# A change to a kernel

A Trainium2 kernel in raw Bass. Each change is traced through the code before it is run; then its result is given, and at the end why.

## The inputs

From the reference program:

~~~python
kernel_name = 'mk_conv_preact_d2_conv_nchw256_r4_2b1e96'
~~~

The reference program's inputs, by name, type and shape:

~~~text
x: float32 [32, 64, 56, 56]
L0_conv_dw_weight: float32 [64, 1, 3, 3]
L0_conv_prelu1_a: float32 [64]
L0_conv_bn1_gamma: float32 [64]
L0_conv_bn1_beta: float32 [64]
L0_conv_bn1_mean: float32 [64]
L0_conv_bn1_var: float32 [64]
L0_conv_pw_weight: float32 [64, 64]
L0_conv_prelu2_a: float32 [64]
L0_conv_bn2_gamma: float32 [64]
L0_conv_bn2_beta: float32 [64]
L0_conv_bn2_mean: float32 [64]
L0_conv_bn2_var: float32 [64]
L1_conv_W: float32 [576, 64]
L1_conv_b: float32 [576]
~~~

## The kernel

This version passes the check below. Parts that the changes do not touch are left out, as marked.

~~~python
from contextlib import ExitStack
import concourse.bass as bass
from concourse import mybir
F32 = mybir.dt.float32
BF16 = mybir.dt.bfloat16
FP16 = mybir.dt.float16
U32 = mybir.dt.uint32
ALU = mybir.AluOpType
ACT = mybir.ActivationFunctionType
AX = mybir.AxisListType
P = 128
RING = 4
X_RING = 3
EPS = 1e-5
def preact_involution_kernel(nc, x, dw, a1, gam1, bet1, mu1, var1, pw, a2, gam2, bet2, mu2, var2, W, b, out):
    B, C, H, WD = x.shape
    KK = 9
    NPIX = H * WD
    TILES = B * C // P
    ROWS = 7
    CH = ROWS * WD
    CHUNKS = H // ROWS
    QUARTERS = CHUNKS // 2
    QP = 2 * CH
    QR = 2 * ROWS
    HP, WP = H + 2, WD + 2
    UNITS = QUARTERS * KK
    SLOTS = 3
    JOBS = CHUNKS // 2
    N_GROUP = 2 * NPIX
    BUFS = 3
    PLANES = 9
    PAIR_K = KK - 1
# ... lines 34 to 36 left out
    with ExitStack() as ctx:
        def sb(name, shape, dt):
            return ctx.enter_context(nc.sbuf_tensor(name, shape, dt))
        def sem(name):
            return ctx.enter_context(nc.semaphore(name))
        xb = sb("xb", [P, X_RING, NPIX], F32)
        signs = sb("signs", [P, 2, HP, WP], BF16)
        q = sb("q", [P, 2, HP, WP], F32)
        mirror = sb("mirror", [P, 2, QUARTERS, ROWS, WP], F32)
        unused = sb("unused", [P, NPIX], BF16)
        ab = sb("ab", [P, 2, 2, 2, CH], BF16)
        prod = sb("prod", [P, BUFS, PLANES, QP], F32)
        ob = sb("ob", [P, 2, QP], F32)
        st = sb("st", [P, RING, 29], F32)
        prm_rows = sb("prm_rows", [10, P], F32)
        prm = sb("prm", [P, 10], F32)
        ident = sb("ident", [P, P], FP16)
        ident_bf = sb("ident_bf", [P, P], BF16)
        pw_k = sb("pw_k", [P, P], BF16)
        dw_diag = sb("dw_diag", [P, KK, P], BF16)
        pw_block = sb("pw_block", [P, P], BF16)
        pw_a = sb("pw_a", [P, P], BF16)
        pw_b = sb("pw_b", [P, P], BF16)
        ident_sg = sb("ident_sg", [P, P], BF16)
        pw_a_sg = sb("pw_a_sg", [P, P], BF16)
        pw_b_sg = sb("pw_b_sg", [P, P], BF16)
        ident_f32 = sb("ident_f32", [P, P], F32)
        w_t = sb("w_t", [P, KK, C], F32)
        bias = sb("bias", [P, KK], F32)
        col = sb("col", [P, 30], F32)
        minus_half = sb("minus_half", [P, 2], F32)
        minus_k_terms = sb("minus_k_terms", [P, 1], BF16)
        dws = sb("dws", [P, KK], F32)
        RAW = KK * C + C + 2 * KK
        raw = prod[:, 0, 0, 0:RAW]
        LARGE = KK * C + KK
        w_raw, b_raw = raw[:, 0:KK * C], raw[:, KK * C:LARGE]
        pw_raw, dw_raw = raw[:, LARGE:LARGE + C], raw[:, LARGE + C:LARGE + C + KK]
        centred = prod[:, 1, 0:4, :].rearrange("p k n -> p (k n)")
        tap_ps = ctx.enter_context(nc.psum_tensor("tap_ps", [P, SLOTS, 2, 512], F32))
        dw_ps = ctx.enter_context(nc.psum_tensor("dw_ps", [P, 2, 512], F32))
        A1, GAM1, BET1, MU1, VAR1, A2, GAM2, BET2, MU2, VAR2 = range(10)
        (RS1, RS2,
         S1, SA, T1, S2, T2,
         SG, NTAU, A_SC, B_SC, A_BI, B_BI,
         HALF_T0, NEG_HALF_T0, KEEP_A, KEEP_B, STEP_A, STEP_B, W_A, W_B,
         TMP, VE1, VE2,
         SGD, NEG_D, S2_SG, NEG_K, NEG_DK, Z_BI) = range(30)
        SUM0, SH0, NM0, SQ0, SHV0, VAR0, RP0, R0, ZS, ZB, INVZ, RATIO, NEG_ZS, HALF_B = range(14)
# ... lines 86 to 91 stand in the diff
            return col[:, n:n + 2]
        def p_(n):
# ... lines 94 to 99 stand in the diff
        bias_ready, w_turned, pw_turned, k_ready, pwk_ready = sem("bias_ready"), sem("w_turned"), sem("pw_turned"), sem("k_ready"), sem("pwk_ready")
        consts_ready, w_copied = sem("consts_ready"), sem("w_copied")
        x_loaded = [sem(f"x_loaded{i}") for i in range(X_RING)]
        sum0_done, nm0_done, sq0_done, var0_done, r0_done = sem("sum0_done"), sem("nm0_done"), sem("sq0_done"), sem("var0_done"), sem("r0_done")
        signs_done, inv_z_done, ratio_done = sem("signs_done"), sem("inv_z_done"), sem("ratio_done")
# ... lines 105 to 111 stand in the diff
            sem("dw_ready"), sem("ab_done"), sem("pw_ready"), sem("relu_done"), sem("h_ready"), sem("x1_done"))
        taps_ready, prod_done = sem("taps_ready"), sem("prod_done")
        summed67, summed45, summed36, summed = sem("summed67"), sem("summed45"), sem("summed36"), sem("summed")
        folded, paired = [sem(f"folded{i}") for i in range(BUFS)], sem("paired")
        mean_added, summed67_first = sem("mean_added"), sem("summed67_first")
        stored = [sem("stored0"), sem("stored1")]
        def wait(eng, s, value):
            if value > 0:
                eng.wait_ge(s, value)
        class Tile:
            def __init__(self, n):
                self.n, self.slot, self.x_slot, self.par = n, n % RING, n % X_RING, n % 2
                self.first, self.last = n == 0, n == TILES - 1
            def count(self, per, plus=0):
                return self.n * per + plus
            def rounds(self, per=16):
                return (self.n // X_RING + 1) * per
        def tiles(place, g, delay=0):
            for n in range(TILES):
                if UNITS * n + EARLY.get(n, {}).get(place, COURSE[place]) + delay == g:
                    yield Tile(n)
        def jobs(g, delay):
            for j in range(JOBS):
                for t in tiles(f"job{j}", g, delay):
                    yield t, j
        def quarters(g, delay):
            qq, rest = divmod(g - delay, KK)
            if not rest and 0 <= qq < TILES * QUARTERS:
                yield Tile(qq // QUARTERS), qq % QUARTERS
        def taps(g):
            if 0 <= g < TILES * UNITS:
                yield Tile(g // UNITS), g % UNITS
        units = range(-2 * UNITS - 4, TILES * UNITS + 2 * UNITS)
        def quarter(t, qq):
            return t.n * QUARTERS + qq
# ... lines 147 to 158 stand in the diff
                    if u % KK != PAIR_K or on_pool(g // KK):
                        freed["tap", g] = len(freed)
                for t, qq in quarters(g, KK):
# ... lines 162 to 168 stand in the diff
                    holder[slot] = use
            return found
        slots = slots_in_turn()
        def rows3(ap):
# ... lines 173 to 186 stand in the diff
            sp.dma_start(xb[:, 0, NPIX // 2:NPIX], x_t[0, :, NPIX // 2:NPIX]).then_inc(x_loaded[0], 16)
            sp.dma_start(xb[:, 1, :], x_t[1]).then_inc(x_loaded[1], 16)
            sp.dma_start(w_raw.rearrange("p (k i) -> p k i", k=KK),
                         W.rearrange("(c k) i -> c k i", k=KK).unsqueeze(0).broadcast_to([2, C, KK, C])).then_inc(w_in, 16)
            sp.dma_start(b_raw, b.rearrange("(c k) -> c k", k=KK).unsqueeze(0).broadcast_to([2, C, KK])).then_inc(w_in, 16)
            for n in range(2, X_RING):
# ... lines 193 to 199 stand in the diff
                             ob[:, qq % 2, :]).then_inc(stored[qq % 2], 16)
            def mirror_half(t, half):
# ... lines 202 to 210 stand in the diff
            for g in units:
                for t, qq in quarters(g, OUT_DELAY + 1):
                    store(t, qq)
                for half in range(2):
                    for t in tiles(f"q{half}", g, 1):
                        if half == 0:
                            wait(sp, taps_ready, t.count(UNITS, -UNITS))
                        mirror_half(t, half)
# ... lines 219 to 221 left out
            for s in stored:
                sp.wait_ge(s, 16 * 2 * TILES)
        @block.gpsimd
        def _(pool):
            pool.memset(ident_f32[:], 0.0).then_inc(pool_set, 1)
# ... lines 227 to 232 stand in the diff
            pool.affine_select(out=ident[:], in_=ident[:], compare_op=ALU.not_equal, fill=1.0, base=0,
                               pattern=[[-1, P]], channel_multiplier=1).then_inc(ident_ready, 1)
            pool.wait_ge(var_eps_ready, 1)
            pool.tensor_tensor(col[:, RS1:RS2 + 1], col[:, VE1:VE2 + 1], minus_half[:], ALU.pow).then_inc(rs_ready, 1)
            pool.wait_ge(consts_ready, 1)
            def s_(t, n):
                return st[:, t.slot, n:n + 1]
            def rstd(t, shuf, own, other, var, var_done, power, pow_done):
                wait(pool, shuf, t.count(1, 1))
                pool.tensor_scalar(s_(t, var), s_(t, own), s_(t, other), EPS * N_GROUP, ALU.add, ALU.add).then_inc(var_done, 1)
                wait(pool, var_done, t.count(1, 1))
                pool.tensor_tensor(s_(t, power), s_(t, var), minus_half[:, 0:1], ALU.pow).then_inc(pow_done, 1)
            def rstd0(t):
                rstd(t, shuffled[1], SQ0, SHV0, VAR0, var0_done, RP0, pow0_done)
            def rstd1(t):
                rstd(t, shuffled[3], SQ1, SHV1, VARIANCE1, var1_done, RP1, pow1_done)
            def fold(t, qq):
                g = quarter(t, qq)
                wait(pool, prod_done, KK * g + 6)
                pool.dma_start(prod[:, g % BUFS, 3:6, :], prod[:, g % BUFS, 0:3, :], accum_op=ALU.add,
                               max_dma_last_dim=6 * QP).then_inc(folded[g % BUFS], 16)
            def add67(t, qq):
                g = quarter(t, qq)
                pr = planes(g)
                if on_pool(g):
# ... lines 258 to 271 stand in the diff
                pr = planes(g)
                pool.wait_ge(folded[g % BUFS], 16 * (g // BUFS + 1))
                pool.tensor_tensor(pr[4], pr[4], pr[5], ALU.add).then_inc(summed45, 1)
            def add36(t, qq):
                g = quarter(t, qq)
                pr = planes(g)
                pool.wait_ge(summed67, g + 1)
                pool.tensor_tensor(pr[3], pr[3], pr[6], ALU.add).then_inc(summed36, 1)
            def final(t, qq):
                g = quarter(t, qq)
                pr = planes(g)
                wait(pool, stored[qq % 2], t.count(16 * 2, 16 * (qq // 2)))
                pool.wait_ge(summed45, g + 1)
                pool.wait_ge(summed36, g + 1)
                pool.tensor_tensor(ob[:, qq % 2, :], pr[3], pr[4], ALU.add).then_inc(summed, 1)
            for g in units:
                for what, delay in ((fold, FOLD_DELAY), (add67, ADD67_DELAY), (add68, ADD68_DELAY), (add45, ADD45_DELAY),
                                    (add36, ADD36_DELAY), (final, OUT_DELAY)):
                    for t, qq in quarters(g, delay):
                        if not (t.last and qq == QUARTERS - 1):
                            what(t, qq)
                for t in tiles("rstd0", g):
                    rstd0(t)
                for t in tiles("rstd1", g):
                    rstd1(t)
# ... lines 297 to 310 stand in the diff
                for k in range(KK):
                    for side in range(2):
                        own = slice(side * C, side * C + C)
                        last = pe.matmul(dw_ps[own, k // 8, (k % 8) * C:(k % 8) * C + C], w_raw[own, k * C:k * C + C],
                                         ident_f32[own, own], start=True, stop=True)
                last.then_inc(w_turned, 1)
            def wait_slot(kind, number):
                before = slots[kind, number][1]
# ... lines 319 to 328 stand in the diff
                qq, k = divmod(u, KK)
                g = t.count(UNITS, u)
                slot = slots["tap", g][0]
                wait_slot("tap", g)
                if g == 0:
# ... lines 334 to 340 stand in the diff
                        first = (2 * qq + side) * ROWS + 1
# ... lines 342 to 356 stand in the diff
                        own = slice(image * C, image * C + C)
# ... lines 358 to 364 stand in the diff
                    mm.then_inc(dw_ready, 1)
# ... lines 366 to 371 stand in the diff
                for n, pw_n in enumerate((pw_a, pw_b)):
                    for chunk in range(2):
                        own = slice(chunk * C, chunk * C + C)
                        for image in range(2):
                            to = slice(image * C, image * C + C)
                            mm = pe.matmul(tap_ps[to, slot, chunk, 0:CH], pw_n[own, own], ab[own, j % 2, n, image, :],
                                           start=(n == 0), stop=(n == 1))
                mm.then_inc(pw_ready, 1)
            def add_h(t, j):
                slot = slots["job", t.count(JOBS, j)][0]
                pe.wait_ge(relu_done, t.count(JOBS, j + 1))
                for n, pw_n in enumerate((pw_a_sg, pw_b_sg)):
                    for chunk in range(2):
                        own = slice(chunk * C, chunk * C + C)
                        for image in range(2):
                            to = slice(image * C, image * C + C)
                            mm = pe.matmul(tap_ps[to, slot, chunk, 0:CH], pw_n[own, own], ab[own, j % 2, n, image, :],
                                           start=False, stop=(n == 1), skip_group_check=True)
                mm.then_inc(h_ready, 1)
            for g in units:
                if once("turn_w", g):
# ... lines 393 to 398 stand in the diff
                for t, j in jobs(g, PW_DELAY):
                    pointwise(t, j)
                for t, j in jobs(g, ADD_H_DELAY):
                    add_h(t, j)
        @block.scalar
# ... lines 404 to 410 stand in the diff
            acts(dws[:], dw_raw, ACT.Sign).then_inc(act_set, 1)
            acts(pw_block[0:C, 0:C], pw_raw[0:C, :], ACT.Sign)
            acts(pw_block[C:P, C:P], pw_raw[C:P, :], ACT.Sign).then_inc(signs_ready, 1)
            def s_(t, n):
                return st[:, t.slot, n:n + 1]
            junk = [None]
            def junk_free(done, value):
                if junk[0]:
                    act.wait_ge(*junk[0])
                junk[0] = done, value
            def conv_act(t, j):
                act.wait_ge(dw_ready, t.count(JOBS, j + 1))
# ... lines 423 to 430 stand in the diff
                bank = tap_ps[:, slot, :, 0:CH]
                acts(bank, bank, ACT.Relu, scale=c_(NEG_D), bias=c_(NEG_DK)).then_inc(relu_done, 1)
            def sum0_first(t):
                for part, ready in ((SUM0, x_first), (SUM0_B, x_loaded[0])):
                    half = slice(part // SUM0_B * NPIX // 2, (part // SUM0_B + 1) * NPIX // 2)
                    act.wait_ge(ready, 16)
                    acts(unused[:, half], xb[:, 0, half], ACT.Copy, scale=-1.0 / N_GROUP, accum_out=s_(t, part)).then_inc(sum0_half, 1)
                act.wait_ge(sum0_half, 2)
                acts(s_(t, SUM0), s_(t, SUM0), ACT.Identity, bias=s_(t, SUM0_B)).then_inc(sum0_done, 1)
                junk[0] = sum0_half, 2
            def sum0(t):
                if t.first:
                    sum0_first(t)
                    return
                act.wait_ge(x_loaded[t.x_slot], t.rounds())
                junk_free(sum0_done, t.count(1, 1))
                acts(unused[:], xb[:, t.x_slot, :], ACT.Copy, scale=-1.0 / N_GROUP, accum_out=s_(t, SUM0)).then_inc(sum0_done, 1)
            def square0(t):
                junk_free(sq0_done, t.count(1, 1))
                acts(unused[:], xb[:, t.x_slot, :], ACT.Square, bias=s_(t, NM0), accum_out=s_(t, SQ0)).then_inc(sq0_done, 1)
            def sum1(t):
                act.wait_ge(x1_done, t.count(JOBS, JOBS))
                wait(act, sum1_done, t.count(1, 0))
                acts(scaled[:], sums[:, t.par, :], ACT.Identity, scale=s_(t, NEG_ZS), bias=s_(t, HALF_B),
                     accum_out=s_(t, SUM1)).then_inc(sum1_done, 1)
            def square1(t):
                act.wait_ge(shuffled[2], t.count(1, 1))
                acts(s_(t, NM1), s_(t, SUM1), ACT.Identity, bias=s_(t, SH1)).then_inc(nm1_done, 1)
                act.wait_ge(nm1_done, t.count(2, 1))
                acts(s_(t, CEN1), s_(t, ZB), ACT.Identity, bias=s_(t, NM1)).then_inc(nm1_done, 1)
# ... lines 461 to 478 stand in the diff
                act.wait_ge(pow0_done, t.count(1, 1))
                if t.first:
                    act.wait_ge(consts_ready, 1)
                acts(s_(t, R0), s_(t, RP0), ACT.Copy, scale=float(N_GROUP) ** 0.5)
                acts(s_(t, ZS), s_(t, RP0), ACT.Copy, scale=float(N_GROUP) ** 0.5, bias=1.0).then_inc(r0_step, 1)
                act.wait_ge(r0_step, t.count(1, 1))
                acts(s_(t, ZB), s_(t, NM0), ACT.Identity, scale=s_(t, R0), bias=c_(Z_BI))
                acts(s_(t, NEG_ZS), s_(t, ZS), ACT.Copy, scale=-1.0 / N_GROUP).then_inc(r0_done, 1)
                act.wait_ge(r0_done, t.count(1, 1))
                acts(s_(t, HALF_B), s_(t, ZB), ACT.Copy, scale=-0.5 / JOBS)
            def q_pass(t):
                if t.first:
# ... lines 491 to 493 left out
                acts(s_(t, QS), s_(t, RP1), ACT.Copy, scale=float(N_GROUP) ** 0.5).then_inc(r1_step, 1)
                acts(s_(t, MEAN1), s_(t, NM1), ACT.Copy, scale=-1.0)
                act.wait_ge(r1_step, t.count(1, 1))
                acts(s_(t, QS_ZS), s_(t, QS), ACT.Copy, scale=s_(t, ZS))
                acts(s_(t, QB), s_(t, CEN1), ACT.Copy, scale=s_(t, QS)).then_inc(r1_done, 1)
                act.wait_ge(r1_done, t.count(1, 1))
                wait(act, prod_done, t.count(UNITS, -UNITS))
            def q_half(t, half):
                a, z = half * H // 2, (half + 1) * H // 2
                acts(q[:, t.par, 1 + a:1 + z, 1:1 + WD], rows3(xb[:, t.x_slot, :])[:, a:z, :], ACT.Identity,
                     scale=s_(t, QS_ZS), bias=s_(t, QB)).then_inc(q_done, 1)
            def centre_bias(t):
                act.wait_ge(inverse_done, t.count(1, 1))
                acts(s_(t, B4), s_(t, INV1), ACT.Identity, bias=bias[:, 4:5]).then_inc(b4_done, 1)
            def add_mean(t, qq):
                g = quarter(t, qq)
                if on_pool(g):
                    act.wait_ge(prod_done, KK * (g + 1))
                    acts(prod[:, g % BUFS, 8, :], prod[:, g % BUFS, 8, :], ACT.Identity, bias=s_(t, MEAN1)).then_inc(mean_added, 1)
            for g in units:
                for t, qq in quarters(g, MEAN_DELAY):
                    add_mean(t, qq)
                for t, j in jobs(g, AB_DELAY):
                    conv_act(t, j)
                for t, j in jobs(g, RELU_DELAY):
                    relu_act(t, j)
                for place, what in (("sum0", sum0), ("sign0", sign0), ("square0", square0), ("scales0", scales0),
                                    ("sum1", sum1), ("square1", square1), ("q0", q_pass)):
                    for t in tiles(place, g):
                        if not (dve_sums(t) and what in (sum0, square0)):
                            what(t)
# ... lines 525 to 530 stand in the diff
        def _(dve):
            v = nc.vector
            steps = [0]
            def then(ins):
                steps[0] += 1
                ins.then_inc(dve_set, 1)
                dve.wait_ge(dve_set, steps[0])
            def s_(t, n):
                return st[:, t.slot, n:n + 1]
            PAIR = [i ^ 1 for i in range(32)]
            def shuffle(t, ready, own, other, shuf):
                wait(dve, ready, t.count(1, 1))
                v.stream_shuffle(s_(t, other), s_(t, own), PAIR).then_inc(shuf, 1)
            def mean0(t):
                shuffle(t, sum0_done, SUM0, SH0, shuffled[0])
            def sum0(t):
# ... lines 547 to 556 stand in the diff
                dve.wait_ge(nm0_done, t.count(1, 1))
            def var0(t):
                shuffle(t, sq0_done, SQ0, SHV0, shuffled[1])
            def mean1(t):
                shuffle(t, sum1_done, SUM1, SH1, shuffled[2])
            def var1(t):
                shuffle(t, sq1_done, SQ1, SHV1, shuffled[3])
            for edge in (signs, q):
# ... lines 565 to 568 left out
            then(v.tensor_copy(prm[:], tap_ps[:, 0, 0, 0:10]))
            v.tensor_scalar(c_(VE1), p_(VAR1), EPS, None, ALU.add)
            v.tensor_scalar(c_(VE2), p_(VAR2), EPS, None, ALU.add).then_inc(var_eps_ready, 1)
            dve.wait_ge(ident_ready, 1)
            then(v.tensor_scalar(c_(SGD), p_(A2), 1.0, -2.0, ALU.is_gt, ALU.mult))
            then(v.tensor_scalar(c_(SGD), c_(SGD), 1.0, None, ALU.add))
# ... lines 575 to 583 stand in the diff
                then(v.tensor_tensor(c_(TMP), c_(s), p_(mu), ALU.mult))
                then(v.tensor_tensor(c_(t), p_(be), c_(TMP), ALU.subtract))
            then(v.tensor_tensor(c_(SA), c_(S1), p_(A1), ALU.mult))
            then(v.tensor_scalar(c_(SG), c_(S1), 0.0, 2.0, ALU.is_ge, ALU.mult))
            then(v.tensor_scalar(c_(SG), c_(SG), -1.0, None, ALU.add))
            then(v.tensor_scalar(c_(NTAU), c_(SA), 0.0, -2.0, ALU.is_ge, ALU.mult))
            then(v.tensor_scalar(c_(NTAU), c_(NTAU), 1.0, None, ALU.add))
            then(v.tensor_tensor(two(A_SC), two(S1), two(SG), ALU.mult))
            then(v.tensor_scalar(two(A_BI), two(SG), c_(T1), None, ALU.mult))
            then(v.tensor_scalar(c_(HALF_T0), c_(T1), 0.0, 0.5, ALU.is_equal, ALU.mult))
            v.tensor_scalar(c_(NEG_HALF_T0), c_(HALF_T0), -1.0, None, ALU.mult)
            v.tensor_scalar(two(KEEP_A), two(A_BI), 0.0, None, ALU.is_le)
            v.tensor_scalar(c_(TMP), c_(HALF_T0), -1.0, 1.0, ALU.mult, ALU.add)
            then(v.tensor_scalar(two(STEP_A), two(A_SC), 0.0, c_(HALF_T0), ALU.not_equal, ALU.mult))
            v.tensor_scalar(two(W_A), two(SG), c_(TMP), None, ALU.mult)
            v.scalar_tensor_tensor(c_(A_BI), c_(A_SC), c_(NEG_HALF_T0), c_(A_BI), ALU.mult, ALU.add)
            then(v.scalar_tensor_tensor(c_(B_BI), c_(B_SC), c_(HALF_T0), c_(B_BI), ALU.mult, ALU.add))
            v.tensor_tensor(two(A_SC), two(A_SC), two(KEEP_A), ALU.mult).then_inc(signs_set, 1)
            v.tensor_tensor(two(STEP_A), two(STEP_A), two(SG), ALU.mult)
            then(v.tensor_scalar(c_(NEG_K), c_(T1), 0.0, None, ALU.is_gt))
            then(v.scalar_tensor_tensor(c_(NEG_K), c_(T1), 0.0, c_(NEG_K), ALU.is_lt, ALU.subtract))
            then(v.tensor_tensor(c_(NEG_K), c_(NEG_K), c_(STEP_A), ALU.add))
            then(v.tensor_tensor(minus_k_terms[:], c_(NEG_K), c_(STEP_B), ALU.add))
            then(v.tensor_scalar(c_(NEG_D), p_(A2), -1.0, None, ALU.add))
            then(v.tensor_tensor(c_(NEG_D), c_(NEG_D), c_(SGD), ALU.mult))
            v.tensor_tensor(c_(S2_SG), c_(S2), c_(SGD), ALU.mult)
            dve.wait_ge(pw_turned, 1)
            v.tensor_copy(pw_k[:], tap_ps[:, 2, 0, 0:P]).then_inc(pwk_ready, 1)
            v.tensor_scalar(pw_a[:], tap_ps[:, 2, 0, 0:P], c_(W_A), None, ALU.mult)
            v.tensor_scalar(pw_b[:], tap_ps[:, 2, 0, 0:P], c_(W_B), None, ALU.mult)
            v.tensor_scalar(pw_a_sg[:], tap_ps[:, 2, 0, P:2 * P], c_(W_A), None, ALU.mult)
            v.tensor_scalar(pw_b_sg[:], tap_ps[:, 2, 0, P:2 * P], c_(W_B), None, ALU.mult)
            dve.wait_ge(k_ready, 1)
            then(v.tensor_copy(c_(NEG_K), tap_ps[:, 2, 1, 0:1]))
            v.tensor_tensor(c_(NEG_DK), c_(NEG_D), c_(NEG_K), ALU.mult)
            then(v.tensor_tensor(c_(TMP), c_(NEG_K), c_(S2), ALU.mult))
            v.tensor_tensor(c_(Z_BI), c_(T2), c_(TMP), ALU.add).then_inc(consts_ready, 1)
            dve.wait_ge(consts_ready, 1)
            def copy_w():
                dve.wait_ge(w_turned, 1)
                v.tensor_copy(w_t[:, 0:8, :].rearrange("p k c -> p (k c)"), dw_ps[:, 0, :])
                v.tensor_copy(w_t[:, 8, :], dw_ps[:, 1, 0:C]).then_inc(w_copied, 1)
# ... lines 626 to 628 left out
            def ratio(t):
                dve.wait_ge(inv_z_done, t.count(1, 1))
                v.tensor_scalar(s_(t, RATIO), s_(t, INVZ), c_(S2_SG), None, ALU.mult).then_inc(ratio_done, 1)
            def x1_sum(t, j):
                if j == 0:
                    dve.wait_ge(ratio_done, t.count(1, 1))
                dve.wait_ge(h_ready, t.count(JOBS, j + 1))
                xj = xb[:, t.x_slot, j * QP:(j + 1) * QP].rearrange("p (a n) -> p a n", a=2)
                slot = slots["job", t.count(JOBS, j)][0]
                v.scalar_tensor_tensor(xj, tap_ps[:, slot, :, 0:CH], s_(t, RATIO), xj, ALU.mult, ALU.add,
                                       accum_out=sums[:, t.par, j:j + 1]).then_inc(x1_done, 1)
            def centre_bias(t):
                wait(dve, r1_step, t.count(1, 1))
                v.reciprocal(s_(t, INV1), s_(t, QS)).then_inc(inverse_done, 1)
            def product(t, u):
                qq, k = divmod(u, KK)
# ... lines 645 to 650 left out
                if k == 0:
                    wait(dve, folded[g % BUFS], 16 * (g // BUFS))
                if k == 3:
                    wait(dve, summed, g - BUFS + 1)
                dve.wait_ge(taps_ready, t.count(UNITS, u + 1))
                r = qq * QR + dy
                psum = tap_ps[:, slots["tap", t.count(UNITS, u)][0], :, 0:CH]
                place = psum if k == PAIR_K and not on_pool(g) else prod[:, g % BUFS, k, :].rearrange("p (j n) -> p j n", j=2)
                v.scalar_tensor_tensor(
                    place.rearrange("p j (a b) -> p j a b", b=WD),
                    psum.rearrange("p j (a b) -> p j a b", b=WD),
                    s_(t, B4) if k == 4 else bias[:, k:k + 1],
                    q[:, t.par, r:r + QR, dx:dx + WD].rearrange("p (j a) b -> p j a b", j=2),
                    ALU.add, ALU.mult).then_inc(prod_done, 1)
            def pair(t, qq):
                g = quarter(t, qq)
                if on_pool(g):
                    return
                dve.wait_ge(prod_done, KK * (g + 1))
                into = prod[:, g % BUFS, 7, :].rearrange("p (j n) -> p j n", j=2)
                v.scalar_tensor_tensor(into, tap_ps[:, slots["tap", KK * g + PAIR_K][0], :, 0:CH], s_(t, MEAN1), into,
# ... lines 672 to 688 stand in the diff
                    v.tensor_copy(bias[:], b_raw).then_inc(bias_ready, 1)
                if once("copy_w", g):
# ... lines 691 to 696 stand in the diff
                    pair(t, qq)
                for place, what in (("sum0", sum0), ("mean0", mean0), ("mean0", nm0), ("square0", square0)):
                    for t in tiles(place, g):
                        if dve_sums(t):
                            what(t)
                for place, what in (("mean0", mean0), ("var0", var0), ("mean1", mean1), ("var1", var1),
                                    ("inverse", centre_bias), ("inv_z", inv_z), ("ratio", ratio)):
                    for t in tiles(place, g):
                        if not (dve_sums(t) and what is mean0):
                            what(t)
            last_quarter(Tile(TILES - 1))
COURSE = {
    'load': -115,
 'sum0': -74,
 'mean0': -73,
# ... lines 712 to 725 left out
 'var1': -11,
# ... lines 727 to 731 left out
EARLY = {
# ... lines 733 to 753 left out
 1: {'sum0': -96,
     'mean0': -95,
# ... lines 756 to 769 left out
     'var1': -8,
# ... lines 771 to 774 left out
 2: {'sum0': -60,
     'mean0': -59,
# ... lines 777 to 780 left out
     'scales0': -50,
     'inv_z': -46,
     'ratio': -45,
     'job0': -43,
     'job1': -38,
# ... lines 786 to 794 stand in the diff
FOLD_DELAY = 6
ADD67_DELAY = 12
ADD68_DELAY = 15
MEAN_DELAY = 9
ADD45_DELAY = 17
# ... lines 800 to 820 left out
~~~

## The check

Each version is built for the chip and then run in the instruction-level simulator with its race detector on. The run must end, and the outputs must be finite and agree with the reference within bounds. A version can fail by a data race, a semaphore race, a deadlock, NaN or inf, wrong values, a read of memory that it has not written, or a refusal by the build. The simulator fills memory that was never written with NaN and refuses most reads of bytes that still belong to an earlier tile.

## Change 1, to the kernel above

~~~diff
--- before.py
+++ after.py
@@ -86,6 +86,8 @@
         SUM1, SH1, NM1, SQ1, SHV1, VARIANCE1, RP1, QS, QB, B4, INV1, QS_ZS, MEAN1, CEN1, SUM0_B = range(14, 29)
         sums = sb("sums", [P, 2, JOBS], F32)
         scaled = sb("scaled", [P, JOBS], F32)
+        squares = sb("squares", [P, JOBS], F32)
+        scaled_squares = sb("scaled_squares", [P, JOBS], F32)
         def c_(n):
             return col[:, n:n + 1]
         def two(n):
@@ -94,6 +96,8 @@
             return prm[:, n:n + 1]
         signed_in, rows_in, w_in, prm_turned = sem("signed_in"), sem("rows_in"), sem("w_in"), sem("prm_turned")
         ident_ready, ident32_ready, pads_ready, half_ready = sem("ident_ready"), sem("ident32_ready"), sem("pads_ready"), sem("half_ready")
+        rows_too = sem("rows_too")
+        squared = sem("squared")
         x_first, sum0_half, signs_part = sem("x_first"), sem("sum0_half"), sem("signs_part")
         pool_set, dve_set, act_set = sem("pool_set"), sem("dve_set"), sem("act_set")
         var_eps_ready, rs_ready, signs_ready, signs_set = sem("var_eps_ready"), sem("rs_ready"), sem("signs_ready"), sem("signs_set")
@@ -105,7 +109,7 @@
         sum1_done, nm1_done, sq1_done, var1_done, r1_done = sem("sum1_done"), sem("nm1_done"), sem("sq1_done"), sem("var1_done"), sem("r1_done")
         shuffled = [sem(f"shuffled_{name}") for name in ("mean0", "var0", "mean1", "var1")]
         pow0_done, pow1_done, r0_step, r1_step = sem("pow0_done"), sem("pow1_done"), sem("r0_step"), sem("r1_step")
-        last_summed = sem("last_summed")
+        last_summed, last_added = sem("last_summed"), sem("last_added")
         q_done, inverse_done, b4_done = sem("q_done"), sem("inverse_done"), sem("b4_done")
         mirrored = [sem("mirrored0"), sem("mirrored1")]
         dw_ready, ab_done, pw_ready, relu_done, h_ready, x1_done = (
@@ -147,12 +151,23 @@
         def dve_sums(t):
             return t.n == 1
         def on_pool(g):
-            return g % 2 == 1
+            return g % 2 == 1 and g < (TILES - 1) * QUARTERS
+        def pooled(g):
+            return sum(on_pool(n) for n in range(g + 1))
+        def kept(g):
+            return g + 1 - pooled(g)
         def planes(g):
             return [prod[:, g % BUFS, n, :] for n in range(PLANES)]
+        def in_ring(t, j):
+            return t.first and j % 2 == 1
+        def dw_banks(t, j):
+            return tap_ps[:, slots["dw", j][0], :, :] if in_ring(t, j) else dw_ps[:, :, :]
         def slots_in_turn():
             freed, holder, found = {}, [None] * SLOTS, {}
             for g in units:
+                for t, j in jobs(g, AB_DELAY):
+                    if in_ring(t, j):
+                        freed["dw", j] = len(freed)
                 for t, j in jobs(g, X1_DELAY):
                     freed["job", t.count(JOBS, j)] = len(freed)
                 for t, u in taps(g):
@@ -162,7 +177,7 @@
                     if not on_pool(quarter(t, qq)):
                         freed["tap", KK * quarter(t, qq) + PAIR_K] = len(freed)
             for g in units:
-                uses = [("tap", g) for _ in taps(g)] + [("job", t.count(JOBS, j)) for t, j in jobs(g, PW_DELAY)]
+                uses = [("dw", j) for t, j in jobs(g, 0) if in_ring(t, j)] + [("tap", g) for _ in taps(g)] + [("job", t.count(JOBS, j)) for t, j in jobs(g, PW_DELAY)]
                 for use in uses:
                     slot = min(range(SLOTS), key=lambda s: freed.get(holder[s], -1))
                     found[use] = slot, holder[slot]
@@ -173,14 +188,13 @@
             return ap.rearrange("p (a b) -> p a b", b=WD)
         def once(place, g):
             return PROLOGUE[place] == g
-        def row(eng, n, v):
+        def row(eng, n, v, landed=rows_in):
             eng.dma_start(prm_rows[n:n + 1, :].rearrange("o (s c) -> o s c", s=2),
-                          v.rearrange("(o c) -> o c", o=1).unsqueeze(1).broadcast_to([1, 2, C])).then_inc(rows_in, 16)
+                          v.rearrange("(o c) -> o c", o=1).unsqueeze(1).broadcast_to([1, 2, C])).then_inc(landed, 16)
         block = ctx.enter_context(nc.Block())
         @block.sync
         def _(sp):
-            for n, v in ((1, gam1), (4, var1), (9, var2)):
-                row(sp, n, v)
+            row(sp, 4, var1)
             sp.dma_start(dw_raw, dw.rearrange("c a i j -> c (a i j)").unsqueeze(0).broadcast_to([2, C, KK])).then_inc(signed_in, 16)
             sp.dma_start(pw_raw, pw.unsqueeze(0).broadcast_to([2, C, C])).then_inc(signed_in, 16)
             sp.dma_start(xb[:, 0, 0:NPIX // 2], x_t[0, :, 0:NPIX // 2]).then_inc(x_first, 16)
@@ -193,7 +207,7 @@
                 sp.dma_start(xb[:, n, :], x_t[n]).then_inc(x_loaded[n], 16)
             def store(t, qq):
                 if t.last and qq == QUARTERS - 1:
-                    sp.wait_ge(last_summed, 4)
+                    sp.wait_ge(last_summed, 2)
                 else:
                     sp.wait_ge(summed, quarter(t, qq) + 1)
                 sp.dma_start(out_t[t.n, :, qq * QP:(qq + 1) * QP],
@@ -202,9 +216,9 @@
                 wait(sp, q_done, t.count(2, half + 1))
                 for side in range(2):
                     own, other = slice(side * C, side * C + C), slice(P - C - side * C, P - side * C)
-                    for qq in range(half * 2, half * 2 + 2):
-                        first = (2 * qq + side) * ROWS + 1
-                        sp.dma_start(mirror[own, t.par, qq, :, :], q[other, t.par, first:first + ROWS, :]).then_inc(mirrored[half], 16)
+                    of_quarters = q[other, t.par, 1:1 + H, :].rearrange("p (q s r) w -> p q s r w", s=2, r=ROWS)
+                    sp.dma_start(mirror[own, t.par, 2 * half:2 * half + 2, :, :],
+                                 of_quarters[:, 2 * half:2 * half + 2, side, :, :]).then_inc(mirrored[half], 16)
             def load(t):
                 sp.wait_ge(q_done, t.count(2, 2 - 2 * X_RING))
                 sp.dma_start(xb[:, t.x_slot, :], x_t[t.n]).then_inc(x_loaded[t.x_slot], 16)
@@ -227,6 +241,8 @@
             pool.memset(ident[:], 0.0).then_inc(pool_set, 1)
             pool.memset(minus_half[:], -0.5).then_inc(pool_set, 1)
             pool.memset(pw_block[:], 0.0).then_inc(half_ready, 1)
+            for n, v in ((0, a1), (7, bet2), (8, mu2)):
+                row(pool, n, v, rows_too)
             pool.wait_ge(pool_set, 3)
             pool.affine_select(out=ident_f32[:], in_=ident_f32[:], compare_op=ALU.not_equal, fill=1.0, base=0,
                                pattern=[[-1, P]], channel_multiplier=1).then_inc(ident32_ready, 1)
@@ -258,14 +274,14 @@
                     pool.wait_ge(prod_done, KK * g + 8)
                     pool.tensor_tensor(pr[6], pr[6], pr[7], ALU.add).then_inc(summed67_first, 1)
                 else:
-                    pool.wait_ge(paired, g // 2 + 1)
+                    pool.wait_ge(paired, kept(g))
                     pool.tensor_tensor(pr[6], pr[6], pr[7], ALU.add).then_inc(summed67, 1)
             def add68(t, qq):
                 g = quarter(t, qq)
                 pr = planes(g)
                 if on_pool(g):
-                    pool.wait_ge(summed67_first, g // 2 + 1)
-                    pool.wait_ge(mean_added, g // 2 + 1)
+                    pool.wait_ge(summed67_first, pooled(g))
+                    pool.wait_ge(mean_added, pooled(g))
                     pool.tensor_tensor(pr[6], pr[6], pr[8], ALU.add).then_inc(summed67, 1)
             def add45(t, qq):
                 g = quarter(t, qq)
@@ -297,14 +313,13 @@
         @block.tensor
         def _(pe):
             pe.wait_ge(ident32_ready, 1)
-            pe.wait_ge(rows_in, 16 * 10)
+            pe.wait_ge(rows_in, 16 * 7)
+            pe.wait_ge(rows_too, 16 * 3)
             pe.matmul(tap_ps[:, 0, 0, 0:10], prm_rows[:], ident_f32[0:10, 0:10], start=True, stop=True).then_inc(prm_turned, 1)
             pe.wait_ge(ident_ready, 1)
             pe.wait_ge(signs_ready, 3)
             pe.matmul(tap_ps[:, 2, 0, 0:P], pw_block[:], ident_bf[:], start=True, stop=True)
             pe.matmul(tap_ps[:, 2, 0, P:2 * P], pw_block[:], ident_sg[:], start=True, stop=True).then_inc(pw_turned, 1)
-            pe.wait_ge(pwk_ready, 1)
-            pe.matmul(tap_ps[:, 2, 1, 0:1], pw_k[:], minus_k_terms[:], start=True, stop=True).then_inc(k_ready, 1)
             def turn_w():
                 pe.wait_ge(w_in, 16 * 2)
                 pe.wait_ge(ab_done, JOBS)
@@ -319,10 +334,12 @@
                 if before is None:
                     return
                 was, n = before
-                if was == "job":
+                if was == "dw":
+                    pe.wait_ge(ab_done, n + 1)
+                elif was == "job":
                     pe.wait_ge(x1_done, n + 1)
                 elif n % KK == PAIR_K and not on_pool(n // KK):
-                    pe.wait_ge(paired, n // KK // 2 + 1)
+                    pe.wait_ge(paired, kept(n // KK))
                 else:
                     pe.wait_ge(prod_done, n + 1)
             def unit(t, u):
@@ -334,7 +351,7 @@
                     pe.wait_ge(w_copied, 1)
                 for half in range(2):
                     if u == half * UNITS // 2:
-                        pe.wait_ge(mirrored[half], t.count(64, 64))
+                        pe.wait_ge(mirrored[half], t.count(32, 32))
                 for out_side in range(2):
                     for side in range(2):
                         own, to = slice(side * C, side * C + C), slice(out_side * C, out_side * C + C)
@@ -342,15 +359,28 @@
                         moving = q[own, t.par, first:first + ROWS, 1:1 + WD] if side == out_side else mirror[own, t.par, qq, :, 1:1 + WD]
                         mm = pe.matmul(rows3(tap_ps[to, slot, side, 0:CH]), w_t[own, k, :], moving, start=True, stop=True)
                 mm.then_inc(taps_ready, 1)
+            def add_to_last(k):
+                g = TILES * QUARTERS - 1
+                pe.wait_ge(ab_done, TILES * JOBS)
+                pe.wait_ge(prod_done, KK * g + k + 1)
+                for half in range(2):
+                    mm = pe.matmul(dw_ps[:, half, 0:CH], ident_f32[:], prod[:, g % BUFS, k, half * CH:half * CH + CH],
+                                   start=(k == 0), stop=(k == PAIR_K - 3))
+                if k == PAIR_K - 3:
+                    mm.then_inc(last_added, 1)
             def depthwise(t, j, taps):
-                if t.first and taps.start == 0:
-                    pe.wait_ge(signs_part, j + 1)
+                if t.n < 2 and taps.start == 0:
+                    pe.wait_ge(signs_part, j + 1 if t.first else 5 + j // 2)
+                    if t.n == 1 and j == 0:
+                        pe.wait_ge(w_copied, 1)
                 elif j == 0 and taps.start == 0:
-                    pe.wait_ge(signs_done, t.count(1, 1))
-                    if t.n == 1:
-                        pe.wait_ge(w_copied, 1)
+                    pe.wait_ge(signs_done, t.count(1, -1))
+                banks = dw_banks(t, j)
                 if taps.start == 0:
-                    wait(pe, ab_done, t.count(JOBS, j))
+                    if in_ring(t, j):
+                        wait_slot("dw", j)
+                    else:
+                        wait(pe, ab_done, j - 1 if t.first else t.count(JOBS, j))
                 for k in taps:
                     dy, dx = divmod(k, 3)
                     for image in range(2):
@@ -358,7 +388,7 @@
                         for chunk in range(2):
                             to = slice(chunk * C, chunk * C + C)
                             first = (2 * j + chunk) * ROWS + dy
-                            mm = pe.matmul(rows3(dw_ps[to, image, 0:CH]), dw_diag[own, k, own],
+                            mm = pe.matmul(rows3(banks[to, image, 0:CH]), dw_diag[own, k, own],
                                            signs[own, t.par, first:first + ROWS, dx:dx + WD],
                                            start=(k == 0), stop=(k == KK - 1))
                 if taps.stop == KK:
@@ -366,6 +396,8 @@
             def pointwise(t, j):
                 slot = slots["job", t.count(JOBS, j)][0]
                 if t.first and j == 0:
+                    pe.wait_ge(pwk_ready, 1)
+                    pe.matmul(tap_ps[:, 2, 1, 0:1], pw_k[:], minus_k_terms[:], start=True, stop=True).then_inc(k_ready, 1)
                     pe.wait_ge(consts_ready, 1)
                 wait_slot("job", t.count(JOBS, j))
                 pe.wait_ge(ab_done, t.count(JOBS, j + 1))
@@ -393,6 +425,9 @@
                     turn_w()
                 for t, u in taps(g):
                     unit(t, u)
+                    if t.last and u in ADD_TO_LAST:
+                        for k in ADD_TO_LAST[u]:
+                            add_to_last(k)
                 for part in range(3):
                     for t, j in jobs(g, part):
                         depthwise(t, j, range(3 * part, 3 * part + 3))
@@ -404,7 +439,7 @@
         def _(act):
             def acts(o, i, f, **kw):
                 return nc.scalar.activation(o, i, f, **kw)
-            for n, v in ((0, a1), (2, bet1), (3, mu1), (5, a2), (6, gam2), (7, bet2), (8, mu2)):
+            for n, v in ((9, var2), (5, a2), (1, gam1), (3, mu1), (2, bet1), (6, gam2)):
                 row(nc.scalar, n, v)
             act.wait_ge(signed_in, 16 * 2)
             act.wait_ge(half_ready, 1)
@@ -423,8 +458,9 @@
                 wait(act, h_ready, t.count(JOBS, j - 1))
                 if t.first and j == 0:
                     act.wait_ge(signs_set, 1)
-                acts(ab[:, j % 2, 0, :, :], dw_ps[:, :, 0:CH], ACT.Sign, scale=c_(A_SC), bias=c_(A_BI))
-                acts(ab[:, j % 2, 1, :, :], dw_ps[:, :, 0:CH], ACT.Sign, scale=c_(B_SC), bias=c_(B_BI)).then_inc(ab_done, 1)
+                banks = dw_banks(t, j)
+                acts(ab[:, j % 2, 0, :, :], banks[:, :, 0:CH], ACT.Sign, scale=c_(A_SC), bias=c_(A_BI))
+                acts(ab[:, j % 2, 1, :, :], banks[:, :, 0:CH], ACT.Sign, scale=c_(B_SC), bias=c_(B_BI)).then_inc(ab_done, 1)
             def relu_act(t, j):
                 slot = slots["job", t.count(JOBS, j)][0]
                 act.wait_ge(pw_ready, t.count(JOBS, j + 1))
@@ -461,18 +497,23 @@
                 act.wait_ge(nm1_done, t.count(2, 2))
                 junk_free(sq1_done, t.count(1, 1))
                 acts(unused[:], xb[:, t.x_slot, :], ACT.Square, scale=s_(t, ZS), bias=s_(t, CEN1), accum_out=s_(t, SQ1)).then_inc(sq1_done, 1)
+            def signs_second(a, z):
+                acts(signs[:, 1, 1 + a:1 + z, 1:1 + WD], rows3(xb[:, 1, :])[:, a:z, :], ACT.Sign,
+                     bias=s_(Tile(1), NM0)).then_inc(signs_part, 1)
             def sign0(t):
                 if not dve_sums(t):
                     act.wait_ge(shuffled[0], t.count(1, 1))
                     acts(s_(t, NM0), s_(t, SUM0), ACT.Identity, bias=s_(t, SH0)).then_inc(nm0_done, 1)
                 act.wait_ge(nm0_done, t.count(1, 1))
+                if t.n == 1:
+                    signs_second(0, 30)
+                    return
                 wait(act, dw_ready, t.count(JOBS, -JOBS))
                 if t.first:
                     act.wait_ge(pads_ready, 4)
                     for n, (a, z) in enumerate(((0, 16), (16, 30), (30, 44), (44, H))):
                         done = acts(signs[:, 0, 1 + a:1 + z, 1:1 + WD], rows3(xb[:, 0, :])[:, a:z, :], ACT.Sign,
                                     bias=s_(t, NM0)).then_inc(signs_part, 1)
-                    acts(s_(t, SUM0_B), s_(t, SUM0_B), ACT.Copy).then_inc(signs_done, 1)
                     return
                 acts(signs[:, t.par, 1:1 + H, 1:1 + WD], rows3(xb[:, t.x_slot, :]), ACT.Sign, bias=s_(t, NM0)).then_inc(signs_done, 1)
             def scales0(t):
@@ -525,6 +566,8 @@
                 for half in range(2):
                     for t in tiles(f"q{half}", g):
                         q_half(t, half)
+                if once("signs_rest", g):
+                    signs_second(30, H)
                 for t in tiles("inverse", g, 1):
                     centre_bias(t)
         @block.vector
@@ -547,10 +590,15 @@
                 dve.wait_ge(x_loaded[t.x_slot], t.rounds())
                 v.tensor_scalar(centred, xb[:, t.x_slot, :], -1.0 / N_GROUP, None, ALU.mult, ALU.add,
                                 accum_out=s_(t, SUM0)).then_inc(sum0_done, 1)
+            def square_piece(t, n):
+                piece = centred[:, n * QP:(n + 1) * QP]
+                then(v.tensor_scalar(piece, xb[:, t.x_slot, n * QP:(n + 1) * QP], s_(t, NM0), None, ALU.add))
+                v.scalar_tensor_tensor(piece, piece, 1.0, piece, ALU.mult, ALU.mult,
+                                       accum_out=squares[:, n:n + 1]).then_inc(squared, 1)
             def square0(t):
-                then(v.tensor_scalar(centred, xb[:, t.x_slot, :], s_(t, NM0), None, ALU.add))
-                v.scalar_tensor_tensor(centred, centred, 1.0, centred, ALU.mult, ALU.mult,
-                                       accum_out=s_(t, SQ0)).then_inc(sq0_done, 1)
+                dve.wait_ge(squared, JOBS)
+                v.tensor_scalar(scaled_squares[:], squares[:], 1.0, None, ALU.mult, ALU.add,
+                                accum_out=s_(t, SQ0)).then_inc(sq0_done, 1)
             def nm0(t):
                 dve.wait_ge(shuffled[0], t.count(1, 1))
                 v.tensor_scalar(s_(t, NM0), s_(t, SUM0), s_(t, SH0), None, ALU.add).then_inc(nm0_done, 1)
@@ -575,9 +623,9 @@
             v.tensor_scalar(ident_sg[:], ident[:], c_(SGD), None, ALU.mult).then_inc(signs_ready, 1)
             v.tensor_copy(ident_bf[:], ident[:]).then_inc(signs_ready, 1)
             dve.wait_ge(act_set, 1)
+            mean0(Tile(0))
             for k in range(KK):
                 v.tensor_scalar(dw_diag[:, k, :], ident[:], dws[:, k:k + 1], None, ALU.mult)
-            mean0(Tile(0))
             dve.wait_ge(rs_ready, 1)
             for g, be, mu, rs, s, t in ((GAM1, BET1, MU1, RS1, S1, T1), (GAM2, BET2, MU2, RS2, S2, T2)):
                 then(v.tensor_tensor(c_(s), p_(g), c_(rs), ALU.mult))
@@ -672,17 +720,15 @@
                                        ALU.add, ALU.add).then_inc(paired, 1)
             def last_quarter(t):
                 ob_n, g = (QUARTERS - 1) % 2, quarter(t, QUARTERS - 1)
-                pr = prod[:, g % BUFS, :, :]
-                dve.wait_ge(prod_done, KK * (g + 1))
-                v.tensor_tensor(pr[:, 0:3, :], pr[:, 0:3, :], pr[:, 3:6, :], ALU.add).then_inc(last_summed, 1)
+                two_banks = dw_ps[:, :, 0:CH]
+                six, seven = (prod[:, g % BUFS, k, :].rearrange("p (j n) -> p j n", j=2) for k in (6, 7))
+                dve.wait_ge(last_added, 1)
+                v.scalar_tensor_tensor(two_banks, two_banks, 0.0, six, ALU.add, ALU.add).then_inc(last_summed, 1)
                 dve.wait_ge(last_summed, 1)
-                dve.wait_ge(mean_added, g // 2 + 1)
-                v.tensor_tensor(pr[:, 0:3, :], pr[:, 0:3, :], pr[:, 6:9, :], ALU.add).then_inc(last_summed, 1)
-                dve.wait_ge(last_summed, 2)
-                v.tensor_tensor(pr[:, 0, :], pr[:, 0, :], pr[:, 1, :], ALU.add).then_inc(last_summed, 1)
-                dve.wait_ge(last_summed, 3)
+                dve.wait_ge(paired, kept(g))
                 dve.wait_ge(stored[ob_n], t.count(16 * 2, 16))
-                v.tensor_tensor(ob[:, ob_n, :], pr[:, 2, :], pr[:, 0, :], ALU.add).then_inc(last_summed, 1)
+                v.scalar_tensor_tensor(ob[:, ob_n, :].rearrange("p (j n) -> p j n", j=2), two_banks, 0.0, seven,
+                                       ALU.add, ALU.add).then_inc(last_summed, 1)
             for g in units:
                 if once("bias", g):
                     dve.wait_ge(w_in, 16 * 2)
@@ -691,6 +737,9 @@
                     copy_w()
                 for t, j in jobs(g, X1_DELAY):
                     x1_sum(t, j)
+                for n in range(JOBS):
+                    if once(f"square_{n}", g):
+                        square_piece(Tile(1), n)
                 for t, u in taps(g):
                     product(t, u)
                 for t, qq in quarters(g, KK):
@@ -786,9 +835,12 @@
      'job2': -33,
      'job3': -28},
 }
-PROLOGUE = {"bias": -58, "turn_w": -47, "copy_w": -46}
+PROLOGUE = {
+    "bias": -50, "turn_w": -46, "copy_w": -45, "signs_rest": -43, "square_0": -56, "square_1": -53, "square_2": -50, "square_3": -47,
+}
 AB_DELAY = 2
 RELU_DELAY = 6
+ADD_TO_LAST = {30: (0,), 31: (1,), 32: (2,), 35: (3, 4, 5)}
 PW_DELAY = 5
 ADD_H_DELAY = 7
 X1_DELAY = 8
~~~

### Trace

1. Hunks in order.
 - New SBUF `squares`, `scaled_squares`; new semaphores `rows_too`, `squared`, `last_added`.
 - `on_pool` is false for the last tile; `pooled`/`kept` count quarters.
 - `in_ring`/`dw_banks` put tile 0's jobs 1 and 3 in `tap_ps` slots; `slots_in_turn` gains "dw" uses.
 - Parameter rows are spread over SP, ACT and Pool.
 - `store` waits for `last_summed` 2; mirror DMAs merge two quarters; `mirrored` target is 32 per tile.
 - Pool and PE waits use `kept`/`pooled`.
 - The PE preamble loses `pwk_ready` and the `pw_k` matmul; both move to `pointwise`.
 - `add_to_last` sums planes 0 to 5 into `dw_ps`.
 - `depthwise` and `sign0` use `signs_part` for tiles 0 and 1.
 - DVE `square0` is cut into pieces.
 - DVE `mean0(Tile(0))` moves ahead of the `dw_diag` loop.
 - `last_quarter` is rewritten; PROLOGUE changes.

2. Parameter rows. SP sends row 4 and ACT sends 9, 5, 1, 3, 2, 6: seven DMAs, 112 on `rows_in`. Pool sends 0, 7, 8: 48 on `rows_too`. PE waits for `16 * 7` and `16 * 3`, both full totals. All ten partitions of `prm_rows` are covered. Closed.

3. Pairing counts. With `QUARTERS` 4 (H = 56, as the four sign strips and 64-count mirrors suggest), g=0 gives kept 1, pooled 0; g=1 gives kept 1, pooled 1; g=2 gives kept 2. In the last tile every quarter adds one to kept. `pair`, `add_mean`, `add67` and `add68` all branch on the same `on_pool(g)`, so increments match waits. In a quarter that is not `on_pool`, the PSUM slot of tap 8 is released by `paired` at `kept(n // KK)`. Closed.

4. Mirrors. `of_quarters[:, 2h:2h+2, side]` begins at padded row 1 + (2qq+side)*7, equal to the old `first`. Each half makes two DMAs, 32 in all, and PE waits `t.count(32, 32)`. The partition stays in dim 0, as the Trainium skill's DMA page requires. Closed.

5. Ring use by depthwise. Can job 1 overwrite `tap_ps[:, 0, 0, 0:10]` before `prm` is copied? The first "dw" use takes slot 0 with holder None if nothing used the ring earlier. The copy to `prm` is ended by `then` before DVE increments `signs_ready` for `ident_sg` and `ident_bf`, and PE passes `pe.wait_ge(signs_ready, 3)` first. The slot 2 reads precede `consts_ready`, which PE awaits before the first `pw_a` and `pw_b` matmuls of `pointwise`. Job 2 in `dw_ps` waits `ab_done` 1, the read of job 0; job 3 reuses a slot through `wait_slot`, where "dw" n waits `ab_done` n+1. Closed on this side.

6. Signs of tile 1. Tile 0 brings `signs_part` to 4; `signs_second(0, 30)` makes 5, `signs_second(30, H)` makes 6. Job 1 reads padded rows up to 3*7+2+6 = 29, inside 1..30; jobs 2 and 3 wait for 6. `signs_done` now starts at tile 2, where `t.count(1, -1)` is 1. The late strip reads xb rows 30 to 55, and `x1_sum` of jobs 2 and 3 follows `h_ready` of jobs that needed part 6. Closed.

7. Square pieces. Each piece covers `QP` elements; four make `NPIX`. `squared` reaches 4 and `square0` waits `JOBS`. Would `square0` of tile 1 come before `square_3` at -47 in the DVE order? Its place in EARLY is left out, as is tile 1's `job0` against `turn_w` at -46. Nothing is concluded from those.

8. Last quarter. `add_to_last` at u=30 waits `prod_done` KK*g+1, product of u=27, already fed by taps issued earlier; at u=35 it needs k=5, u=32. No cycle is seen. `start` is at k=0 and `stop` at k=5, once per bank of `dw_ps`, two separate banks, after `ab_done` TILES*JOBS. DVE waits `last_added`, adds plane 6, waits `last_summed` 1, then adds plane 7, which `pair` made into 7+8+mean. Each op has one PSUM tensor input and the PSUM output is fp32, as the PSUM page allows. `pair` also waited for `prod_done` KK*(g+1), covering plane 6. SP's wait of 2 matches. Closed.

9. The move of `mean0(Tile(0))`. The DVE order is now:
 `dve.wait_ge(act_set, 1)`, `mean0(Tile(0))`, then nine `v.tensor_scalar(dw_diag[:, k, :], ident[:], dws[:, k:k + 1], ...)` without an increment of their own. The reader is PE in `depthwise`: `dw_diag[own, k, own]`. What orders the two?
 Before the change there were two covers. PE waited in its preamble for `pwk_ready`, which DVE increments well after the `dw_diag` loop. Also `signs_part` came from ACT after `shuffled[0]`, incremented by a DVE shuffle behind the loop.
 
10. Remaining paths for tile 0, job 0, part 0, one by one.
 - PE preamble: `ident32_ready`, `rows_in`, `rows_too` and `ident_ready` come from Pool or DMAs. `signs_ready` 3 comes from ACT and from DVE's `ident_sg` and `ident_bf`, all ahead of the loop.
 - `depthwise`: `pe.wait_ge(signs_part, 1)`; `wait(pe, ab_done, -1)` is skipped.
 - ACT behind `signs_part`: `shuffled[0]` 1, now incremented before the loop; `nm0_done`, ACT's own; `pads_ready` 4. The DVE lines from the `prm` copy to `consts_ready` are all printed and none increments `pads_ready`; the padding loop `for edge in (signs, q)` stands ahead of them.
 - `consts_ready` and `signs_set` lie after the loop, but the first is waited by ACT in `scales0` and by PE in `pointwise`, and the second in `conv_act` after `dw_ready`. `conv_act` and `pointwise` for job 0 follow depthwise job 0. `scales0` needs `pow0_done`, hence `sq0_done`, from `square0` behind `sign0` in ACT order.
 - Pool waits `consts_ready` before its loop, but no Pool increment behind that wait feeds `sign0` for tile 0.
 - `turn_w` has `pe.wait_ge(ab_done, JOBS)`, which needs all four jobs first.
 So no chain leads from the `dw_diag` writes to their first PE reads. Engines are independent and meet only through semaphores, as the Trainium skill's architecture page states. The write by DVE and read by PE of `dw_diag` are unordered.

11. Does timing hide it? Nine 128-element DVE ops probably finish before ACT's sign strip, so values may well be right and NaN may not occur. That is no ordering; a race detector working from the waits still sees the pair.

12. Weighing. The certain finding is the missing edge from the `dw_diag` loop to `depthwise` of tile 0, caused jointly by moving `mean0` up and moving `pwk_ready` into `pointwise`. It is met in the prologue, ahead of the last-quarter code. The unseen schedule places could give a deadlock, but nothing printed shows it. The forecast is a data race on `dw_diag` in SBUF.

Verdict before the run: it fails with a data race (chance of passing: 10 in 100).

### Result

The version failed with a data race.

~~~text
RaceCondition: Single-core race (core 0)
READ(dw_diag) without proper synchronization with prior op WRITE(dw_diag) which is DVE instruction #17, but this READ is only synchronized with DVE instructions through #16.
Prior Instruction I-9011 : DVE TensorScalarPtr out=[dt.bfloat16@dw_diag_set:[[1152, 128], [1, 128]]] in=[dt.float16@ident_set:[[128, 128], [1, 128]], dt.float32@dws_set:[[9, 128], [1, 1]]] op0=AluOpType.mult reverse0=False op1=AluOpType.bypass reverse1=False apply_transpose=False is_tensor_scalar_addr=False is_scalar_tensor_tensor=False is_tensor_tensor_scan=False negate_second_output=False 
Current Instruction I-1329 :  PE Matmult wait:S[signs_part]>=1 out=[dt.float32@dw_ps_set:[[1024, 64], [1, 392]]] in=[dt.bfloat16@signs_set:[[6728, 64], [58, 7], [1, 56]], dt.bfloat16@dw_diag_set:[[1152, 64], [1, 64]]] start_tensor_calc=True stop_tensor_calc=False tile_size=(64, 64) tile_position=(0, 0) 
~~~

## Trying a fix

Steps 9 and 10 found this fault: DVE instruction #17 is a `dw_diag` write, the PE Matmult waits only for `signs_part` at 1, and that chain reaches DVE no further than #16. A repair must signal all nine writes to the first reader, leaving the early `mean0` in place.

~~~diff
--- before.py
+++ after.py
@@ -99,4 +99,5 @@
         rows_too = sem("rows_too")
         squared = sem("squared")
+        diag_ready = sem("diag_ready")
         x_first, sum0_half, signs_part = sem("x_first"), sem("sum0_half"), sem("signs_part")
         pool_set, dve_set, act_set = sem("pool_set"), sem("dve_set"), sem("act_set")
@@ -370,4 +371,6 @@
                     mm.then_inc(last_added, 1)
             def depthwise(t, j, taps):
+                if t.first and j == 0 and taps.start == 0:
+                    pe.wait_ge(diag_ready, KK)
                 if t.n < 2 and taps.start == 0:
                     pe.wait_ge(signs_part, j + 1 if t.first else 5 + j // 2)
@@ -626,5 +629,5 @@
             mean0(Tile(0))
             for k in range(KK):
-                v.tensor_scalar(dw_diag[:, k, :], ident[:], dws[:, k:k + 1], None, ALU.mult)
+                v.tensor_scalar(dw_diag[:, k, :], ident[:], dws[:, k:k + 1], None, ALU.mult).then_inc(diag_ready, 1)
             dve.wait_ge(rs_ready, 1)
             for g, be, mu, rs, s, t in ((GAM1, BET1, MU1, RS1, S1, T1), (GAM2, BET2, MU2, RS2, S2, T2)):
~~~

Nine writes raise `diag_ready` to `KK`, and PE waits for all nine before its first depthwise matmul; later ones follow in PE order. The DVE loop needs only `mean0`, which needs ACT's `sum0_done`, so no cycle through depthwise appears. The remaining risk is a second fault hidden behind this one, most of all in the left-out places of tile 1's `square0` and jobs against the new prologue entries. The printed waits elsewhere look complete, so passing is more likely. Chance of passing: 83 in 100.

The patched version passed the check.

The run confirms that the missing `dw_diag` edge was the fault and that no second one shows; the patched version was not run on a chip. The patch cures it and keeps all of the change, giving up only a start of depthwise before the nine writes. The forecast's "needs only `mean0`" is false: `dve.wait_ge(act_set, 1)` and `dve.wait_ge(ident_ready, 1)` also stand before the loop. One increment on the ninth write would serve too. The try's "must signal all nine writes to the first reader" is stricter than the need: the first part of depthwise reads taps 0 to 2 only, so waits for 3, 6 and 9 ahead of job 0's three parts would also order every read.

## Why change 1 failed

The rule comes from the Trainium skill's architecture overview: engines run independently, and only a semaphore orders a write on one with a read on another. Before the change, two semaphore edges that served other data also protected the weights, since both the shuffle and the increment of `pwk_ready` stood behind the loop.

On a chip, nothing holds PE back either, so stale weights are possible; whether timing would hide it is not run.

The trace in hindsight. Steps 9 and 10 decided, step 10 by excluding every other path to `signs_part`; both hold. The message's shapes also confirm step 3's H = 56, since 6728 = 2 * 58 * 58 and 392 = 7 * 56. Step 7 left the places of `square0` and `job0` open because their lines of EARLY are left out; the patched version's pass settles that doubt for the simulator, along with step 12's possible deadlock. Step 11's claim that the nine writes probably finish first is a guess, not run.

To carry over. When a producer's increment is moved ahead of other writes on its engine, or a wait is moved later on the consumer, list every buffer that the old edge also covered, and find or add a semaphore path from each of those writes to the first read of what it wrote.
